# A change to a kernel

A Trainium2 kernel in raw Bass. Each change is traced through the code before it is run; then its result is given, and at the end why.

## The inputs

From the reference program:

~~~python
kernel_name = 'mk_decoder_postln_d1_seqx_r4_9c9e71'
~~~

The reference program's inputs, by name, type and shape:

~~~text
x: float32 [4, 512, 1024]
ctx_4096: float32 [4, 1601, 1024]
L0_attn_w_down: float32 [128, 1024]
L0_attn_b_down: float32 [128]
L0_attn_w_up: float32 [1024, 128]
L0_attn_b_up: float32 [1024]
L0_attn_gate1: float32 []
L0_attn_hy_in_w: float32 [552, 128]
L0_attn_hy_conv_w: float32 [288, 1, 7]
L0_attn_hy_conv_b: float32 [288]
L0_attn_hy_dt_bias: float32 [4]
L0_attn_hy_A_log: float32 [4]
L0_attn_hy_D: float32 [4]
L0_attn_hy_fcD_w: float32 [4, 256]
L0_attn_hy_norm_w: float32 [256]
L0_attn_hy_out_w: float32 [128, 256]
L0_xattn_Wq_d: float32 [1024, 128]
L0_xattn_W_qk: float32 [128, 1024]
L0_xattn_Wkv_d: float32 [1024, 64]
L0_xattn_Wv_u: float32 [64, 1024]
L0_ffn_gate_w: int32 [1024, 3584]
L0_ffn_gate_z: int32 [8, 3584]
L0_ffn_gate_s: float32 [8, 3584]
L0_ffn_up_w: int32 [1024, 3584]
L0_ffn_up_z: int32 [8, 3584]
L0_ffn_up_s: float32 [8, 3584]
L0_ffn_down_w: int32 [3584, 1024]
L0_ffn_down_z: int32 [28, 1024]
L0_ffn_down_s: float32 [28, 1024]
~~~

## The kernel

This version passes the check below. Parts that the changes do not touch are left out, as marked.

~~~python
import concourse.bass as bass
from concourse import mybir
from contextlib import ExitStack
F32 = mybir.dt.float32
F32R = mybir.dt.float32r
I32 = mybir.dt.int32
ALU = mybir.AluOpType
ACT = mybir.ActivationFunctionType
AX = mybir.AxisListType.X
P = 128
L, NB = 4, 512
TOK = L * NB
HID = 1024
KC = HID // P
QT = NB // P
NT = TOK // P
DM, DIN, DST, NH, HD, TAPS = 128, 256, 16, 4, 64, 7
CONV = DIN + 2 * DST
ZD = DIN + 2 * NH
RING = 4
INTER = 3584
NKV = 1601
LAT = 64
KCHUNK = [402, 400, 400, 399]
KSTART = [0, 402, 802, 1202]
CW = 402
CSTART = [0, 402, 804, NKV - CW]
NCH = L * len(CSTART)
CXR = 3
WINDOWS = (range(0, 3), range(3, 7), range(7, 8))
PAIR_BANK = (3, 4, 5, 3, 4, 5, 2, 3)
NXC = L * QT * CONV
NSZ = L * QT * DIN
KEYS_AT = 5
CN_STEPS = (6, 7)
NKT = -(-NKV // P)
KPAD = NKT * P
CN_TURNS = [range(0, 8), range(8, NKT)]
HEADS = 16
def keys_of(shared):
    out, at = {}, 0
    for name, n in (("kv", KPAD), ("wqk", HEADS * LAT), ("wv", HEADS * LAT),
                    ("wqs", 4 * LAT), ("cn", L * NKT * LAT)):
        out[name] = shared[:, at:at + n]
        at += n
    out["wqk"] = out["wqk"].rearrange("p (h e) -> p h e", e=LAT)
    out["wqs"] = out["wqs"].rearrange("p (j a e) -> p j a e", j=2, a=2)
    out["cn"] = out["cn"].rearrange("p (b t e) -> p b t e", b=L, e=LAT)
    return out
def mixer(nc, d, ctxT, wkv_in, wqd_in, wqk_in, wv_in, kvd, cq, ident, shared, x1):
    with ExitStack() as ctx:
        def sb(name, shape, dt=F32):
            return ctx.enter_context(nc.sbuf_tensor(name, shape, dt))
        def sem(name):
            return ctx.enter_context(nc.semaphore("a_" + name))
        T, V, S, G, Q = nc.tensor, nc.vector, nc.scalar, nc.gpsimd, nc.sync
        first, small = sem("first"), sem("small")
        xin, xres, stored = [sem("xin0"), sem("xin1")], [sem(f"xres{k}") for k in range(RING)], [sem(f"out{k}") for k in range(RING)]
        s_down, s_gelu, s_xmid = sem("down"), sem("gelu"), sem("xmid")
        s_clamp, s_aexp, s_gexp, s_ones, s_half, s_prep = (sem(n) for n in ("clamp", "aexp", "gexp", "ones", "half", "prep"))
        s_z, s_sz, s_dt = sem("z"), sem("sz"), sem("dt")
        s_abs, s_exp, s_ln, s_e1, s_decay_in, s_decay = (sem(n) for n in ("abs", "exp", "ln", "e1", "decay_in", "decay"))
# ... lines 63 to 119 left out
        ps = [ctx.enter_context(nc.psum_tensor(f"a_ps{k}", [P, 512], F32)) for k in range(8)]
# ... lines 121 to 126 left out
        MIXES = (3, 0, 1, 2)
        CHUNKS = [(l, b) for b in MIXES for l in reversed(range(L))]
        OUTS = MIXES
# ... lines 130 to 144 left out
            def residual(t):
                Q.dma_start(xr[:, t % RING, :], d["x"][t * P:(t + 1) * P, :]).then_inc(xres[t % RING], 16)
# ... lines 147 to 181 left out
            def channels_first(i, k):
                l, b = CHUNKS[k]
                T.wait_ge(s_xc, i * NT + k + 1)
                if k >= 2:
                    T.wait_ge(s_xst, i * NT + k - 1)
                else:
                    T.wait_ge(s_dt, (i + 1) * NT)
                for c in range(2):
                    ins = T.transpose(ps[k % 2][:, c * P:(c + 1) * P], xc[:, l, b, c * P:(c + 1) * P], ident[:, :])
                ins.then_inc(s_tr, 1)
            def x_fcd(i, k):
                l, b = CHUNKS[k]
                t = l * QT + b
                T.wait_ge(s_xst, i * NT + k + 1)
                for c in range(2):
                    ins = T.matmul(ps[2][:, t * NH:(t + 1) * NH], xst[:, c, t * P:(t + 1) * P], fcd[:, c, :],
                                   start=(c == 0), stop=(c == 1))
                return ins
            def context(window):
                for pair in WINDOWS[window]:
                    for j in (2 * pair, 2 * pair + 1):
                        T.wait_ge(s_cin[j % CXR], 16 * (j // CXR + 1))
                        for c in range(KC):
                            for z in range(2):
                                ins = T.matmul(ps[PAIR_BANK[pair]][z * LAT:(z + 1) * LAT, j % 2 * CW // 2:(j % 2 + 1) * CW // 2],
                                               wkv[:, c, :], cx[:, j % CXR, c, z * CW // 2:(z + 1) * CW // 2], start=(c == 0), stop=(c == KC - 1))
                        ins.then_inc(s_cmm, 1)
# ... lines 209 to 260 left out
            def up(t):
                if t >= 2:
                    T.wait_ge(s_res, 2 * (t - 1))
                for n in range(2):
                    ins = T.matmul(ps[2 * (t % 2) + n][:, :], u[:, t * P:(t + 1) * P], wup[:, n * 512:(n + 1) * 512],
                                   start=True, stop=True)
                ins.then_inc(s_up, 1)
            def turn_back(t):
                T.wait_ge(s_out, t + 1)
                for h in range(2):
                    if t:
                        T.wait_ge(s_xT, 2 * (t - 1) + h + 1)
                    for c in range(4):
                        ins = T.transpose(ps[4 + h][:, c * P:(c + 1) * P], xo[:, t % RING, (4 * h + c) * P:(4 * h + c + 1) * P], ident[:, :])
                    ins.then_inc(s_back, 1)
# ... lines 276 to 288 left out
            def turn_keys(k):
                T.wait_ge(s_kin, 32)
                T.wait_ge(s_pad, 1)
                if k:
                    T.wait_ge(s_cn, k)
                for t in CN_TURNS[k]:
                    ins = T.transpose(ps[7][:, (t - CN_TURNS[k][0]) * LAT:(t - CN_TURNS[k][0] + 1) * LAT],
                                      keys["kv"][0:LAT, t * P:(t + 1) * P], ident[0:LAT, 0:LAT])
                ins.then_inc(s_cnp, 1)
# ... lines 298 to 316 left out
            def keep_context(pair):
                S.wait_ge(s_cmm, 2 * pair + 2)
                if pair >= 2:
                    S.wait_ge(s_kvout[pair % 2], 64 * (pair // 2))
                S.copy(kv[:, pair % 2, :, :], ps[PAIR_BANK[pair]][:, 0:CW].rearrange("p (j k) -> p j k", j=2)).then_inc(s_cev, 1)
                S.wait_ge(s_cev, pair + 1)
                for j in (2 * pair, 2 * pair + 1):
                    for z in range(2):
                        seen = 4 * CW - NKV if j % 4 == 3 and z == 0 else 0
                        k0 = CSTART[j % 4] + z * CW // 2
                        S.dma_start(kvd[j // 4, :, k0 + seen:k0 + CW // 2],
                                    kv[z * LAT:(z + 1) * LAT, pair % 2, j % 2, seen:CW // 2]).then_inc(s_kvout[pair % 2], 16)
# ... lines 329 to 340 left out
                def channels_first(k):
                    l, b = CHUNKS[k]
                    t = l * QT + b
                    S.wait_ge(s_tr, i * NT + k + 1)
                    S.copy(xst[:, :, t * P:(t + 1) * P],
                           ps[k % 2][:, 0:2 * P].rearrange("p (c k) -> p c k", c=2)).then_inc(s_xst, 1)
# ... lines 347 to 353 left out
                def rms_norm(n):
                    b = OUTS[n]
                    S.wait_ge(s_yz, i * QT + n + 1)
                    for l in range(L):
                        ins = S.activation(sz[:, l, b, :], y[:, l, b, :], ACT.Square, accum_out=ss[:, b * L + l:b * L + l + 1])
                    ins.then_inc(s_sq, 1)
                    S.wait_ge(s_mean, i * QT + n + 1)
                    S.activation(rs[:, b * L:(b + 1) * L], rs[:, b * L:(b + 1) * L], ACT.Sqrt).then_inc(s_root, 1)
                def project_out(n):
                    b = OUTS[n]
                    if n == 0:
                        S.wait_ge(s_fcd, i + 1)
                    for z in range(2):
                        S.wait_ge(s_turn, i * 2 * QT + 2 * n + z + 1)
                        S.copy(xst_v[:, :, 2 * z:2 * z + 2, b, :],
                               ps[z][:, :].rearrange("p (c l k) -> p c l k", c=2, l=2)).then_inc(s_turned, 1)
                    S.wait_ge(s_proj, i * QT + n + 1)
                    S.copy(by_group(u[:, :])[:, :, b, :], ps[6 + n % 2][:, :].rearrange("p (l k) -> p l k", l=L)).then_inc(s_u, 1)
# ... lines 372 to 386 left out
            def std(t):
                S.wait_ge(s_var, t + 1)
                S.activation(rstd[:, t % RING:t % RING + 1], rstd[:, t % RING:t % RING + 1], ACT.Sqrt).then_inc(s_std, 1)
            def normalise(t):
                r = t % RING
                if t >= RING:
                    S.wait_ge(stored[r], 16 * (t // RING))
                S.wait_ge(s_nmr, t + 1)
                S.activation(xo[:, r, :], xr[:, r, :], ACT.Identity, bias=nmr[:, r:r + 1], scale=rstd[:, r:r + 1]).then_inc(s_out, 1)
                S.wait_ge(s_out, t + 1)
                S.dma_start(x1[t * P:(t + 1) * P, :], xo[:, r, :]).then_inc(stored[r], 16)
            def keep_turned(t):
                if t >= 2:
                    S.wait_ge(s_lat, t - 1)
                for h in range(2):
                    S.wait_ge(s_back, 2 * t + h + 1)
                    S.copy(xT[:, t % 2, 4 * h:4 * h + 4, :], ps[4 + h][:, :].rearrange("p (c k) -> p c k", c=4)).then_inc(s_xT, 1)
            def keep_latent(b):
                S.wait_ge(s_lat, QT * (b + 1))
                S.copy(cq[:, b * NB:(b + 1) * NB], ps[6 + b % 2][:, :]).then_inc(s_cq, 1)
            def keep_keys(k):
                S.wait_ge(s_cnp, k + 1)
                chunk = CN_TURNS[k]
                S.copy(keys["cn"][:, 0, chunk[0]:chunk[-1] + 1, :],
                       ps[7][:, 0:len(chunk) * LAT].rearrange("p (t e) -> p t e", e=LAT)).then_inc(s_cn, 1)
# ... lines 412 to 423 left out
        def vector():
            n = 0
            def own(ins):
                nonlocal n
                n += 1
                ins.then_inc(s_own, 1)
# ... lines 430 to 450 left out
            for i in range(2):
# ... lines 452 to 489 left out
                for t in range(L):
                    for lo, hi, i_c, half in ((0, t, t - 1, 0), (t + 1, L, t + 1, 1)):
                        for s in range(lo, hi):
                            V.tensor_tensor(mm[:, :, t, s, :], gg[:, :, i_c, s].unsqueeze(2).broadcast_to([P, QT, NH]),
                                            dt[:, s, :, half * NH:(half + 1) * NH], ALU.mult)
                V.wait_ge(s_fcd, i + 1)
                for t in range(L):
# ... lines 497 to 501 left out
                V.wait_ge(s_decay, i + 1)
                for t, s, r, half in ((2, 0, 1, 0), (3, 1, 2, 0), (3, 0, 1, 0), (1, 3, 2, 1), (0, 2, 1, 1), (0, 3, 1, 1)):
                    ins = V.tensor_tensor(mm[:, :, t, s, :], mm[:, :, t, s, :], da[:, r, :, half * NH:(half + 1) * NH], ALU.mult)
                own(ins)
                V.wait_ge(s_own, n)
                for t, s, r, half in ((3, 0, 2, 0), (0, 3, 2, 1)):
                    ins = V.tensor_tensor(mm[:, :, t, s, :], mm[:, :, t, s, :], da[:, r, :, half * NH:(half + 1) * NH], ALU.mult)
                ins.then_inc(s_weights, 1)
                V.wait_ge(s_weights, i + 1)
# ... lines 511 to 521 left out
                    V.tensor_tensor(y[:, :, b, :], y[:, :, b, :], sz[:, :, b, :], ALU.mult).then_inc(s_yz, 1)
                def rms_norm(k):
                    b = OUTS[k]
                    r = slice(b * L, (b + 1) * L)
                    V.wait_ge(s_sq, i * QT + k + 1)
                    V.tensor_scalar(rs[:, r], ss[:, r], 1.0 / DIN, 1e-5, ALU.mult, ALU.add).then_inc(s_mean, 1)
                    V.wait_ge(s_root, i * QT + k + 1)
                    own(V.reciprocal(rs[:, r], rs[:, r]))
                    V.wait_ge(s_own, n)
                    V.tensor_tensor(y[:, :, b, :], y[:, :, b, :], rs[:, r].unsqueeze(2).broadcast_to([P, L, DIN]),
                                    ALU.mult).then_inc(s_normed, 1)
                mix(OUTS[0])
                for k in range(1, QT):
                    mix(OUTS[k])
                    rms_norm(k - 1)
                rms_norm(QT - 1)
            V.wait_ge(s_u, 2 * QT)
            own(V.tensor_scalar(xmid[:, :], xmid[:, :], gates[:, 0:1], None, ALU.mult))
            V.wait_ge(s_own, n)
            V.scalar_tensor_tensor(out=u[:, :], in0=u[:, :], scalar=gates[:, 1:2], in1=xmid[:, :],
                                   op0=ALU.mult, op1=ALU.add).then_inc(s_mix, 1)
            def project(t):
                nonlocal n
                r = t % RING
                V.wait_ge(s_bup, t + 1)
                V.wait_ge(s_up, t + 1)
                for k in range(2):
                    sl = slice(k * 512, (k + 1) * 512)
                    V.scalar_tensor_tensor(out=xr[:, r, sl], in0=xr[:, r, sl], scalar=2.0, in1=ps[2 * (t % 2) + k][:, :],
                                           op0=ALU.mult, op1=ALU.add).then_inc(s_res, 1)
                for k in range(2):
                    V.wait_ge(s_res, 2 * t + k + 1)
                    own(V.bn_stats(stats[:, r, k, :], xr[:, r, k * 512:(k + 1) * 512]))
                V.wait_ge(s_own, n)
                if t >= RING:
                    V.wait_ge(s_out, t - RING + 1)
                own(V.bn_aggr(mv[:, r, :], stats[:, r, :, :].rearrange("p a b -> p (a b)")))
                V.wait_ge(s_own, n)
                V.tensor_scalar(rstd[:, r:r + 1], mv[:, r, 1:2], 1e-5, None, ALU.add).then_inc(s_var, 1)
            def normalise(t):
                r = t % RING
                V.wait_ge(s_std, t + 1)
                own(V.reciprocal(rstd[:, r:r + 1], rstd[:, r:r + 1]))
                V.wait_ge(s_own, n)
                V.tensor_scalar(nmr[:, r:r + 1], mv[:, r, 0:1], rstd[:, r:r + 1], -1.0,
                                ALU.mult, ALU.mult).then_inc(s_nmr, 1)
            for t in range(NT):
                project(t)
                if t:
                    normalise(t - 1)
            normalise(NT - 1)
        def gpsimd():
            G.wait_ge(s_half, 1)
            def first_weights():
                G.wait_ge(s_mix, 1)
                G.memset(keys["kv"][:, NKV:KPAD], 0.0).then_inc(s_pad, 1)
                G.wait_ge(s_early, 32)
                G.tensor_copy(keys["wqs"][:, 0, :, :], keys["wqk"][:, 0:1, :].broadcast_to([P, 2, LAT]))
            for t in range(NT):
                if t == KEYS_AT:
                    first_weights()
                G.wait_ge(xres[t % RING], 16 * (t // RING + 1))
                G.tensor_tensor(xr[:, t % RING, :], xr[:, t % RING, :], bup[:, :], ALU.add).then_inc(s_bup, 1)
        sync()
        tensor()
        scalar()
        vector()
        gpsimd()
        nc.all_engine_barrier()
NHEAD = L * HEADS
UNITS = QT
PAIRS = 2 * NHEAD
SCOL = [110, 512, 1136, 1536]
SIDE = [(110, 912, 0, 802), (1136, 1935, 802, NKV)]
GROUPS = [4, 4, 4, 1]
TURNS = [(0, 0), (0, 1), (0, 2), (1, 0), (1, 1), (1, 2), (0, 3)]
BY_ACT = [(0, 2, 3, 6), (0, 3, 6)]
BY_DVE = [(1, 4, 5), (1, 2, 4, 5)]
CN_AT = {(3, 2): (1, 0), (4, 2): (1, 1), (6, 2): (2, 0), (7, 2): (2, 1), (10, 2): (3, 0), (11, 2): (3, 1)}
NBLK = INTER // P
BLOCKS = [(n, j) for j in range(NBLK) for n in "gud"]
PER_BATCH = len(BLOCKS) // L
LN_AT = 2
def heads_blocks(g):
    b, h = g // HEADS, g % HEADS
    return range(b * PER_BATCH + min(2 * h, PER_BATCH), b * PER_BATCH + min(2 * h + 2, PER_BATCH))
def ring_events():
    out = [("project", 0, 0)]
    for g in range(NHEAD + 1):
        for q in range(UNITS):
            if q == 0 and g:
                out += [("turn", 2 * g - 1, e) for e in (3, 4, 5, 6)]
            elif g < NHEAD and q:
                out += [("turn", 2 * g + (q - 1) // 2, e) for e in {1: (0, 1, 2), 2: (3, 4, 5, 6), 3: (0, 1, 2)}[q]]
            if q == 1 and g % 2 and g < NHEAD - 1:
                out.insert(-1, ("project", g + 1, 0))
            if q == 3 and g and g % 2 == 0:
                out.append(("output", g // 2 - 1, 0))
            if (g, q) in CN_AT:
                out.append(("cn", *CN_AT[g, q]))
    return out
def attention(nc, d, kvd, cq, ident, shared, raw, wint, x1, x2):
    with ExitStack() as ctx:
        def sb(name, shape, dt=F32):
            return ctx.enter_context(nc.sbuf_tensor(name, shape, dt))
        def sem(name):
            return ctx.enter_context(nc.semaphore("b_" + name))
        T, V, S, G, Q = nc.tensor, nc.vector, nc.scalar, nc.gpsimd, nc.sync
        kin = [sem(f"kin{b}") for b in range(L)]
        yin, stored = [sem("yin0"), sem("yin1")], [sem("stored0"), sem("stored1")]
        s_zero, s_kh0, s_kl0, s_kh, s_kl = (sem(n) for n in ("zero", "kh0", "kl0", "kh", "kl"))
        s_cnp, s_cn = sem("cn_ps"), sem("cn")
        s_q, s_qh, s_ql = sem("q"), sem("qh"), sem("ql")
        s_sa, s_sb, s_ma, s_mb, s_nm, s_ex = (sem(n) for n in ("sa", "sb", "max_a", "max_b", "nm", "ex"))
        s_tr, s_pa, s_pd, s_pv, s_ot = (sem(n) for n in ("tr", "p_act", "p_dve", "pv", "ot"))
        s_sm, s_rd, s_oc, s_op, s_yo, s_ya = (sem(n) for n in ("sm", "rd", "ot_copy", "out_ps", "yo", "ya"))
        s_own, s_var, s_std, s_nmr, s_norm = sem("vector_own"), sem("var"), sem("std"), sem("nmr"), sem("norm")
        s_rin, s_sub, s_cast = [sem("raw0"), sem("raw1")], sem("sub"), sem("cast")
        s_wout = [sem("wint0"), sem("wint1")]
        keys = keys_of(shared)
        wqk, wv, cn = (keys[n] for n in ("wqk", "wv", "cn"))
        y = [sb(f"b_y{j}", [P, QT, HID]) for j in range(2)]
        kvs = [keys["kv"], sb("b_kv1", [P, KPAD])]
        kh = [sb(f"b_kh{j}", [P, KPAD], F32R) for j in range(2)]
        kl = [sb(f"b_kl{j}", [P, KPAD], F32R) for j in range(2)]
        qs = [sb(f"b_qs{j}", [P, 2, NB], F32R) for j in range(2)]
        pr_all = sb("b_pr", [P, UNITS * KPAD])
        pt_all = sb("b_pt", [P, 2 * NKT * 2 * P])
        ot = sb("b_ot", [P, NB])
        yo = sb("b_yo", [P, 2, QT, 2 * LAT])
        rw = [sb(f"b_rw{j}", [P, HID], I32) for j in range(2)]
        rz = [sb(f"b_rz{j}", [P, HID], I32) for j in range(2)]
        mx = sb("b_mx", [P, 2])
        nm = sb("b_nm", [P, 2])
        den = sb("b_den", [P, 2, QT, 2])
        rd = sb("b_rd", [P, 2, QT])
        stats = sb("b_stats", [P, QT, 2, 6])
        mv = sb("b_mv", [P, QT, 2])
        rstd = sb("b_rstd", [P, QT])
        nmr = sb("b_nmr", [P, QT])
        sc = ctx.enter_context(nc.psum_tensor("b_sc", [P, 4 * 512], F32))
        tp = [ctx.enter_context(nc.psum_tensor(f"b_tp{k}", [P, 512], F32)) for k in range(3)]
        po = ctx.enter_context(nc.psum_tensor("b_po", [P, 512], F32))
        pr = [pr_all[:, q * KPAD:(q + 1) * KPAD] for q in range(UNITS)]
        pt = [pt_all[:, j * NKT * 2 * P:(j + 1) * NKT * 2 * P].rearrange("p (t e) -> p t e", t=NKT) for j in range(2)]
        x1_v = x1.rearrange("(b q p) f -> b p q f", b=L, p=P)
        x2_v = x2.rearrange("(b q p) f -> b p q f", b=L, p=P)
        EVENTS = ring_events()
        AT = {ev: n for n, ev in enumerate(EVENTS)}
        PER_HEAD = [len(BY_ACT[0]) + len(BY_ACT[1]), len(BY_DVE[0]) + len(BY_DVE[1])]
        def bank(ev):
            return tp[AT[ev] % 3]
        def copied(eng, pi, e):
            s = pi % 2
            if e in BY_ACT[s]:
                eng.wait_ge(s_pa, pi // 2 * PER_HEAD[0] + s * len(BY_ACT[0]) + BY_ACT[s].index(e) + 1)
            else:
                eng.wait_ge(s_pd, pi // 2 * PER_HEAD[1] + s * len(BY_DVE[0]) + BY_DVE[s].index(e) + 1)
        def bank_free(eng, ev):
            if AT[ev] >= 3:
                kind, g, e = EVENTS[AT[ev] - 3]
                if kind == "turn":
                    copied(eng, g, e)
                elif kind == "project":
                    eng.wait_ge(s_ql, g + 2)
                elif kind == "cn":
                    eng.wait_ge(s_cn, 2 * (g - 1) + e + 1)
                else:
                    eng.wait_ge(s_yo, g + 1)
        def sync():
            def load(i):
                if i < len(BLOCKS):
                    n, j = BLOCKS[i]
                    if i >= 2:
                        Q.wait_ge(s_wout[i % 2], 16 * (i // 2))
                    Q.dma_start(rw[i % 2][:, :], raw[n + "w"][j, :, :]).then_inc(s_rin[i % 2], 16)
                    Q.dma_start(rz[i % 2][:, :], raw[n + "z"][j:j + 1, :].broadcast_to([P, HID])).then_inc(s_rin[i % 2], 16)
            def block(i):
                n, j = BLOCKS[i]
                Q.wait_ge(s_cast, i + 1)
                Q.dma_start(wint[n][j, :, :], rw[i % 2][:, :].bitcast(F32)).then_inc(s_wout[i % 2], 16)
                load(i + 2)
            def batch_out(b):
                Q.wait_ge(s_norm, QT * (b + 1))
                Q.dma_start(x2_v[b, :, :, :], y[b % 2][:, :, :]).then_inc(stored[b % 2], 16)
                if b + 2 < L:
                    Q.wait_ge(stored[b % 2], 16)
                    load_residual(b + 2)
            def load_residual(b):
                Q.dma_start(y[b % 2][:, :, :], x1_v[b, :, :, :]).then_inc(yin[b % 2], 16)
            def load_keys(b):
                for z in range(2):
                    Q.dma_start(kvs[b % 2][z * LAT:(z + 1) * LAT, 0:NKV], kvd[b, :, :]).then_inc(kin[b], 16)
# ... lines 715 to 721 left out
            for b in range(L):
                for i in range(b * PER_BATCH, (b + 1) * PER_BATCH):
                    block(i)
                    if i == 8:
                        Q.wait_ge(s_kl, 1)
                        Q.wait_ge(s_cnp, 2)
                        load_keys(3)
                    if b and i == b * PER_BATCH + PER_BATCH - 4:
                        batch_out(b - 1)
            batch_out(L - 1)
            for k in range(2):
                Q.wait_ge(stored[k], 16 * L // 2)
                Q.wait_ge(s_wout[k], 16 * len(BLOCKS) // 2)
        def tensor():
            def turn_latent(b, k):
                ev = ("cn", b, k)
                T.wait_ge(kin[b], 32)
                bank_free(T, ev)
                chunk = CN_TURNS[k]
                for t in chunk:
                    ins = T.transpose(bank(ev)[:, (t - chunk[0]) * LAT:(t - chunk[0] + 1) * LAT],
                                      kvs[b % 2][0:LAT, t * P:(t + 1) * P], ident[0:LAT, 0:LAT])
                ins.then_inc(s_cnp, 1)
            def project(g):
                ev = ("project", g, 0)
                bank_free(T, ev)
                b, h = g // HEADS, g % HEADS
                T.matmul(bank(ev)[:, :], wqk[:, h:h + 2, :].rearrange("p a e -> p (a e)"), cq[:, b * NB:(b + 1) * NB],
                         start=True, stop=True).then_inc(s_q, 1)
            def scores(g, q):
                u, b = g * UNITS + q, g // HEADS
                for half in range(2):
                    if u:
                        T.wait_ge(s_ex, 2 * u - 1 + half)
                    else:
                        T.wait_ge(s_kl0, half + 1)
                    for n in (2 * half, 2 * half + 1):
                        w = KCHUNK[n] + KCHUNK[n] % 2
                        for z, k in enumerate((kh, kl)):
                            ins = T.matmul(sc[:, SCOL[n]:SCOL[n] + w], qs[g // 2 % 2][:, g % 2, q * P:(q + 1) * P],
                                           k[b % 2][:, KSTART[n]:KSTART[n] + w], start=(z == 0), stop=(z == 1))
                    ins.then_inc(s_sb if half else s_sa, 1)
            def turn(pi, e):
                ev = ("turn", pi, e)
                z, k = TURNS[e]
                bank_free(T, ev)
                u = 2 * pi + z
                T.wait_ge(s_ex, 2 * (2 * pi + 1) + 2 if k == 3 else 2 * u + 1 + (k > 0))
                n = 0
                for z in ((0, 1) if k == 3 else (z,)):
                    for c in range(4 * k, 4 * k + GROUPS[k]):
                        ins = T.transpose(bank(ev)[:, n * P:(n + 1) * P], pr[(2 * pi + z) % UNITS][:, c * P:(c + 1) * P], ident[:, :])
                        n += 1
                ins.then_inc(s_tr, 1)
            def weigh(pi, part):
                b, s = pi // 2 // HEADS, pi % 2
                if part == 0:
                    if pi >= 2:
                        T.wait_ge(s_ot, pi // 2)
                    copied(T, pi, 6)
                    copied(T, pi, 5)
                    if b and pi // 2 % HEADS == 0 and s == 0:
                        T.wait_ge(s_cn, 2 * b)
                for t in (range(0, 7), range(7, NKT))[part]:
                    z = t % 2
                    ins = T.matmul(po[z * LAT:(z + 1) * LAT, s * 256:(s + 1) * 256], cn[:, b, t, :], pt[s][:, t, :],
                                   start=(t < 2), stop=(t >= NKT - 2))
                if part == 1:
                    ins.then_inc(s_pv, 1)
            def output(j):
                ev = ("output", j, 0)
                T.wait_ge(s_ot, 2 * j + 2)
                bank_free(T, ev)
                n = j % (HEADS // 2)
                for q in range(QT):
                    ins = T.matmul(bank(ev)[:, q * P:(q + 1) * P], ot[:, q * P:(q + 1) * P],
                                   wv[:, n * P:(n + 1) * P], start=True, stop=True)
                ins.then_inc(s_op, 1)
            project(0)
            for g in range(NHEAD + 1):
                for q in range(UNITS):
                    if g < NHEAD:
                        if q == 0:
                            T.wait_ge(s_ql, g + 1)
                            if g == 0:
                                T.wait_ge(s_zero, 2)
                            elif g % HEADS == 0:
                                T.wait_ge(s_kl, g // HEADS)
                        scores(g, q)
                    if q == 0 and g:
                        for e in (3, 4, 5, 6):
                            turn(2 * g - 1, e)
                        weigh(2 * g - 2, 1)
                    if q == 1 and g < NHEAD:
                        turn(2 * g, 0)
                        turn(2 * g, 1)
                        if g % 2 and g < NHEAD - 1:
                            project(g + 1)
                        turn(2 * g, 2)
                    if q == 1:
                        if g:
                            weigh(2 * g - 1, 0)
                    if q == 2:
                        if g < NHEAD:
                            for e in (3, 4, 5, 6):
                                turn(2 * g, e)
                        if (g, q) in CN_AT:
                            turn_latent(*CN_AT[g, q])
                        if g:
                            weigh(2 * g - 1, 1)
                    if q == 3:
                        if g < NHEAD:
                            for e in (0, 1, 2):
                                turn(2 * g + 1, e)
                        if g and g % 2 == 0:
                            output(g // 2 - 1)
                        if g < NHEAD:
                            weigh(2 * g, 0)
        def scalar():
            for half, (lo, hi, k0, k1) in enumerate(SIDE):
                S.copy(kh[0][:, k0:k1], kvs[0][:, k0:k1]).then_inc(s_kh0, 1)
            def project(g):
                ps = bank(("project", g, 0))
                S.wait_ge(s_q, g // 2 + 1)
                S.copy(qs[g // 2 % 2][0:LAT, 0, :], ps[0:LAT, :]).then_inc(s_qh, 1)
                S.copy(qs[g // 2 % 2][LAT:P, 1, :], ps[LAT:P, :]).then_inc(s_qh, 1)
            def turn(pi, e):
                z, k = TURNS[e]
                if e not in BY_ACT[pi % 2]:
                    return
                ev = ("turn", pi, e)
                S.wait_ge(s_tr, 7 * pi + e + 1)
                if e == 0 and pi >= 2:
                    S.wait_ge(s_pv, pi - 1)
                if k == 3:
                    S.copy(pt[pi % 2][:, 12, :], bank(ev)[:, 0:2 * P]).then_inc(s_pa, 1)
                else:
                    S.copy(pt[pi % 2][:, 4 * k:4 * k + 4, z * P:(z + 1) * P],
                           bank(ev)[:, :].rearrange("p (t e) -> p t e", e=P)).then_inc(s_pa, 1)
            def out_latent(g):
                S.wait_ge(s_pv, 2 * g + 2)
                if g >= 2 and g % 2 == 0:
                    S.wait_ge(s_op, g // 2)
                S.copy(ot[g % 2 * LAT:(g % 2 + 1) * LAT, :], po[0:LAT, :]).then_inc(s_oc, 1)
            def std(b):
                S.wait_ge(s_var, b + 1)
                S.activation(rstd[:, :], rstd[:, :], ACT.Sqrt).then_inc(s_std, 1)
            project(0)
            for g in range(NHEAD + 1):
                for q in range(UNITS):
                    u = g * UNITS + q
                    late = {0: (2 * g - 1, 3, (6,)), 1: (2 * g, 0, (2,)), 2: (2 * g, 3, (6,)), 3: (2 * g + 1, 0, ())}[q]
                    pi, e, rest = late
                    if 0 <= pi < PAIRS and (g < NHEAD or q == 0):
                        turn(pi, e)
                    if g < NHEAD:
                        if q == 0 and g >= 2:
                            S.wait_ge(s_rd, g - 1)
                        if u >= UNITS:
                            S.wait_ge(s_tr, 7 * ((u - UNITS) // 2) + 7)
                        S.wait_ge(s_nm, u + 1)
                        for half, (lo, hi, k0, k1) in enumerate(SIDE):
                            S.activation(pr[q][:, k0:k1], sc[:, lo:hi], ACT.Exp, bias=nm[:, u % 2:u % 2 + 1],
                                         scale=0.125, accum_out=den[:, g % 2, q, half:half + 1]).then_inc(s_ex, 1)
                    if q == 1 and g % 2 and g < NHEAD - 1:
                        project(g + 1)
                    if 0 <= pi < PAIRS and (g < NHEAD or q == 0):
                        for e in rest:
                            turn(pi, e)
                    if q == 2 and g:
                        out_latent(g - 1)
                    if q == 3 and g % HEADS == LN_AT + 2 and g > HEADS:
                        std(g // HEADS - 1)
            std(L - 1)
            for k in range(QT):
                S.wait_ge(s_nmr, L)
                if k % 2:
                    S.activation(y[1][:, k, :], y[1][:, k, :], ACT.Identity, bias=nmr[:, k:k + 1], scale=rstd[:, k:k + 1]).then_inc(s_norm, 1)
        def vector():
            own = 0
            for t in (kh[0], kl[0], kh[1], kl[1]):
                ins = V.memset(t[:, NKV:KPAD].bitcast(F32), 0.0)
            ins.then_inc(s_zero, 1)
            def low_keys(half):
                at = (slice(None), slice(*SIDE[half][2:]))
                V.wait_ge(s_kh0, half + 1)
                V.tensor_tensor(kl[0][at], kvs[0][at], kh[0][at].bitcast(F32), ALU.subtract).then_inc(s_kl0, 1)
            def keep_latent(b, k):
                chunk = CN_TURNS[k]
                V.wait_ge(s_cnp, 2 * (b - 1) + k + 1)
                V.tensor_copy(cn[:, b, chunk[0]:chunk[-1] + 1, :],
                              bank(("cn", b, k))[:, 0:len(chunk) * LAT].rearrange("p (t e) -> p t e", e=LAT)).then_inc(s_cn, 1)
            def project(g):
                ps = bank(("project", g, 0))
                q = qs[g // 2 % 2]
                V.wait_ge(s_qh, g + 1)
                V.tensor_tensor(q[LAT:P, 0, :], ps[0:LAT, :], q[0:LAT, 0, :].bitcast(F32), ALU.subtract).then_inc(s_ql, 1)
                V.wait_ge(s_qh, g + 2)
                V.tensor_tensor(q[0:LAT, 1, :], ps[LAT:P, :], q[LAT:P, 1, :].bitcast(F32), ALU.subtract).then_inc(s_ql, 1)
            def turn(pi, e):
                z, k = TURNS[e]
                if e not in BY_DVE[pi % 2]:
                    return
                V.wait_ge(s_tr, 7 * pi + e + 1)
                if e == 1 and pi >= 2:
                    V.wait_ge(s_pv, pi - 1)
                V.tensor_copy(pt[pi % 2][:, 4 * k:4 * k + 4, z * P:(z + 1) * P],
                              bank(("turn", pi, e))[:, :].rearrange("p (t e) -> p t e", e=P)).then_inc(s_pd, 1)
            def sums(g):
                V.wait_ge(s_ex, (g + 1) * UNITS * 2)
                if g >= 2 and g % 2 == 0:
                    V.wait_ge(s_yo, g // 2)
                V.tensor_tensor(rd[:, g % 2, :], den[:, g % 2, :, 0], den[:, g % 2, :, 1], ALU.add).then_inc(s_sm, 1)
                V.wait_ge(s_sm, g + 1)
                V.reciprocal(rd[:, g % 2, :], rd[:, g % 2, :]).then_inc(s_rd, 1)
            def out_latent(g):
                V.wait_ge(s_oc, g + 1)
                h = slice(g % 2 * LAT, (g % 2 + 1) * LAT)
                V.tensor_tensor(ot[h, :], po[LAT:P, :], ot[h, :], ALU.add).then_inc(s_ot, 1)
            def output(j):
                V.wait_ge(s_op, j + 1)
                V.wait_ge(s_rd, 2 * j + 2)
                if j >= 2:
                    V.wait_ge(s_ya, j - 1)
                V.tensor_tensor(yo[:, j % 2, :, :].rearrange("p q (h e) -> p q h e", h=2),
                                bank(("output", j, 0))[:, :].rearrange("p (q h e) -> p q h e", q=QT, h=2),
                                rd[:, :, :].rearrange("p h q -> p q h").unsqueeze(3).broadcast_to([P, QT, 2, LAT]), ALU.mult).then_inc(s_yo, 1)
            def statistics(b, q, c):
                nonlocal own
                if q == 0 and c == 0:
                    V.wait_ge(s_ya, HEADS // 2 * (b + 1))
                V.bn_stats(stats[:, q, c, :], y[b % 2][:, q, c * 512:(c + 1) * 512]).then_inc(s_own, 1)
                own += 1
            def variance(b):
                nonlocal own
                V.wait_ge(s_own, own)
                for q in range(QT):
                    ins = V.bn_aggr(mv[:, q, :], stats[:, q, :, :].rearrange("p a b -> p (a b)"))
                ins.then_inc(s_own, 1)
                own += 1
                V.wait_ge(s_own, own)
                V.tensor_scalar(rstd[:, :], mv[:, :, 1], 1e-5, None, ALU.add).then_inc(s_var, 1)
            def factors(b):
                nonlocal own
                V.wait_ge(s_std, b + 1)
                V.reciprocal(rstd[:, :], rstd[:, :]).then_inc(s_own, 1)
                own += 1
                V.wait_ge(s_own, own)
                V.scalar_tensor_tensor(out=nmr[:, :], in0=mv[:, :, 0], scalar=-1.0, in1=rstd[:, :],
                                       op0=ALU.mult, op1=ALU.mult).then_inc(s_nmr, 1)
            def norm_piece(g, q):
                b, h = g // HEADS - 1, g % HEADS
                if b < 0:
                    return
                if LN_AT <= h < LN_AT + 2:
                    statistics(b, 2 * (h - LN_AT) + q // 2, q % 2)
                elif h == LN_AT + 2 and q == 1:
                    variance(b)
                elif h == LN_AT + 3 and q == 1:
                    factors(b)
            low_keys(0)
            project(0)
            low_keys(1)
            V.memset(kvs[1][:, NKV:KPAD], 0.0)
            for q in range(UNITS):
                ins = V.memset(pr[q][:, NKV:KPAD], 0.0)
            ins.then_inc(s_zero, 1)
            for g in range(NHEAD + 1):
                for q in range(UNITS):
                    u = g * UNITS + q
                    if g < NHEAD:
                        if u:
                            V.wait_ge(s_nm, u)
                        for half, (lo, hi, k0, k1) in enumerate(SIDE):
                            V.wait_ge(s_sb if half else s_sa, u + 1)
                            V.tensor_reduce(mx[:, half:half + 1], sc[:, lo:hi], AX, ALU.max).then_inc(s_mb if half else s_ma, 1)
                        if u >= 2:
                            V.wait_ge(s_ex, 2 * (u - 1))
                        V.wait_ge(s_mb, u + 1)
                        V.tensor_scalar(nm[:, u % 2:u % 2 + 1], mx[:, 0:1], mx[:, 1:2], -0.125, ALU.max, ALU.mult).then_inc(s_nm, 1)
                    pi, es = {0: (2 * g - 1, (4, 5)), 1: (2 * g, (1,)), 2: (2 * g, (4, 5)), 3: (2 * g + 1, (1, 2))}[q]
                    if 0 <= pi < PAIRS and (g < NHEAD or q == 0):
                        for e in es:
                            turn(pi, e)
                    if (g, q) in CN_AT:
                        keep_latent(*CN_AT[g, q])
                    if q == 0 and g:
                        sums(g - 1)
                    if q == 1 and g % 2 and g < NHEAD - 1:
                        project(g + 1)
                    if q == 2 and g:
                        out_latent(g - 1)
                    if q == 3 and g and g % 2 == 0:
                        output(g // 2 - 1)
                    if g < NHEAD:
                        norm_piece(g, q)
            for q in range(QT):
                for c in range(2):
                    statistics(L - 1, q, c)
            variance(L - 1)
            factors(L - 1)
            V.wait_ge(s_nmr, L)
            for k in (0, 2):
                V.tensor_scalar(y[1][:, k, :], y[1][:, k, :], rstd[:, k:k + 1], nmr[:, k:k + 1], ALU.mult, ALU.add).then_inc(s_norm, 1)
        def gpsimd():
            def split_keys(b):
                if b >= 2:
                    G.wait_ge(s_sb, UNITS * HEADS * (b - 1))
                G.wait_ge(kin[b], 32)
                G.tensor_copy(kh[b % 2][:, 0:NKV], kvs[b % 2][:, 0:NKV]).then_inc(s_kh, 1)
                G.wait_ge(s_kh, b)
                G.tensor_tensor(kl[b % 2][:, 0:NKV], kvs[b % 2][:, 0:NKV], kh[b % 2][:, 0:NKV].bitcast(F32), ALU.subtract).then_inc(s_kl, 1)
            def output(j):
                b, h = 2 * j // HEADS, 2 * j % HEADS
                if h == 0:
                    G.wait_ge(yin[b % 2], 16 * (b // 2 + 1))
                G.wait_ge(s_yo, j + 1)
                yh = y[b % 2][:, :, h * LAT:(h + 2) * LAT]
                G.tensor_tensor(yh, yh, yo[:, j % 2, :, :], ALU.add).then_inc(s_ya, 1)
            def normalise(b):
                G.wait_ge(s_nmr, b + 1)
                for k in range(QT):
                    G.tensor_scalar(y[b % 2][:, k, :], y[b % 2][:, k, :], rstd[:, k:k + 1], nmr[:, k:k + 1],
                                    ALU.mult, ALU.add).then_inc(s_norm, 1)
            def prepare(i):
                G.wait_ge(s_rin[i % 2], 32 * (i // 2 + 1))
                G.tensor_tensor(rw[i % 2][:, :], rw[i % 2][:, :], rz[i % 2][:, :], ALU.subtract).then_inc(s_sub, 1)
                G.wait_ge(s_sub, i + 1)
                G.tensor_copy(rw[i % 2][:, :].bitcast(F32R), rw[i % 2][:, :]).then_inc(s_cast, 1)
            G.wait_ge(s_zero, 2)
            split_keys(1)
            for g in range(NHEAD):
                if g and g % 2 == 0:
                    output(g // 2 - 1)
                if g % HEADS == LN_AT + 4 and g > HEADS:
                    normalise(g // HEADS - 1)
                if g % HEADS == 1 and 1 <= g // HEADS <= 2:
                    split_keys(g // HEADS + 1)
                for i in heads_blocks(g):
                    prepare(i)
            output(NHEAD // 2 - 1)
        sync()
        tensor()
        scalar()
        vector()
        gpsimd()
        nc.all_engine_barrier()
NI = INTER // P
HALF = TOK // 2
HT = HALF // P
NB2 = HALF // 512
XR = 4
STEPS = [(x, lag) for x, lag in zip(
    "u0 d6 g4 u1 d7 g5 u2 d0 g6 u3 g7 d1 g0 d2 u4 g1 d3 u5 g2 d4 u6 g3 d5 u7".split(),
    (0, 3, 1, 0, 3, 1, 0, 2, 1, 0, 1, 2, 0, 2, 0, 0, 2, 0, 0, 2, 0, 0, 2, 0))]
PERIODS = NI + 3
KEPT = 4
ADDED = [f"{n}{k}" for n in "ug" for k in range(1, KEPT)]
EVICTED = [f"{n}{k}" for n in "ug" for k in range(KEPT)]
def ffn(nc, d, wint, x2, y_out):
    with ExitStack() as ctx:
        def sb(name, shape, dt=F32):
            return ctx.enter_context(nc.sbuf_tensor(name, shape, dt))
        def sem(name):
            return ctx.enter_context(nc.semaphore("c_" + name))
        T, V, S, G, Q = nc.tensor, nc.vector, nc.scalar, nc.gpsimd, nc.sync
        small = sem("small")
        xin, stored = [sem(f"xin{k}") for k in range(XR)], [sem(f"out{k}") for k in range(XR)]
        s_w = {n: [sem(f"w_{n}{k}") for k in range(2)] for n in "gud"}
        s_p = {n: sem("p_" + n) for n in "gud"}
        s_a = {n: sem("a_" + n) for n in "gud"}
        s_e, s_add, s_silu, s_h, s_hh, s_hl = (sem(n) for n in ("evicted", "added", "silu", "h", "hh", "hl"))
        s_turn, s_xh, s_xl, s_acc_v, s_acc_g = (sem(n) for n in ("turn", "xh", "xl", "acc_v", "acc_g"))
        s_back, s_own, s_var, s_std, s_nmr, s_out = (sem(n) for n in ("back", "vector_own", "var", "std", "nmr", "normalised"))
        ident = sb("c_ident", [P, P])
        sd = sb("c_sd", [P, KC, NI])
        sgu = sb("c_sgu", [P, 2 * KC, NI])
        xs = sb("c_xs", [P, XR, HID])
        xh = sb("c_xh", [P, KC, HALF], F32R)
        xl = sb("c_xl", [P, KC, HALF], F32R)
        acc = sb("c_acc", [P, KC, HALF])
        w = {n: [sb(f"c_{n}w_int{j}", [P, HID], F32R) for j in range(2)] for n in "gud"}
        part = {n: [sb(f"c_sum_{n}{j}", [P, HALF]) for j in range(2)] for n in "gu"}
        scaled = [sb(f"c_scaled{j}", [P, HALF]) for j in range(2)]
        sg = sb("c_sg", [P, HALF])
        h = sb("c_h", [P, HALF])
        hh = [sb(f"c_hh{j}", [P, HALF], F32R) for j in range(2)]
        hl = [sb(f"c_hl{j}", [P, HALF], F32R) for j in range(2)]
        stats = sb("c_stats", [P, XR, 2, 6])
        mv = sb("c_mv", [P, XR, 2])
        rstd = sb("c_rstd", [P, XR])
        nmr = sb("c_nmr", [P, XR])
        pair = [ctx.enter_context(nc.psum_tensor(f"c_ps{k}", [P, HALF], F32)) for k in range(4)]
        x2_v = x2.rearrange("(f t p) n -> f t p n", f=2, p=P)
        out_v = y_out.rearrange("(f t p) n -> f t p n", f=2, p=P)
        SEQ = [[(p, x, p - lag) for p in range(PERIODS) for x, lag in STEPS if 0 <= p - lag < NI] for f in range(2)]
        SLOT = {(x, j): n for n, (p, x, j) in enumerate(SEQ[0])}
        def consumed(eng, f, x, j):
            n, k = x[0], int(x[1])
            t = f * NI + j
            if x in EVICTED:
                eng.wait_ge(s_e, t * len(EVICTED) + EVICTED.index(x) + 1)
            elif n == "d":
                eng.wait_ge(s_a[n], t * KC + k + 1)
            else:
                eng.wait_ge(s_a[n], t * (KC - KEPT) + k - KEPT + 1)
        def scale(x, j):
            n, k = x[0], int(x[1])
            return sd[:, k, j:j + 1] if n == "d" else sgu[:, "gu".index(n) * KC + k, j:j + 1]
        def sync():
            Q.dma_start(ident[:, :], d["ident"]).then_inc(small, 16)
            Q.dma_start(sd[:, :, :], d["sd"]).then_inc(small, 16)
            Q.dma_start(sgu[:, :, :], d["gus"]).then_inc(small, 16)
            def load(n, t):
                if t < 2 * NI:
                    if t >= 2:
                        Q.wait_ge(s_p[n], (t - 1) * KC)
                    Q.dma_start(w[n][t % 2][:, :].bitcast(F32), wint[n][t % NI, :, :]).then_inc(s_w[n][t % 2], 16)
            for f in range(2):
                for t in range(HT):
                    if t >= XR:
                        Q.wait_ge(s_turn, 2 * (f * HT + t - XR + 1))
                    elif f:
                        Q.wait_ge(stored[t % XR], 16 * (HT // XR))
                    Q.dma_start(xs[:, t % XR, :], x2_v[f, t]).then_inc(xin[t % XR], 16)
                if f == 0:
# ... lines 1148 to 1203 left out
        def scalar():
            S.wait_ge(small, 48)
            def evict(f, x, j):
                n, k = x[0], int(x[1])
                t = f * NI + j
                if k == 0:
                    if t >= 2:
                        S.wait_ge(s_silu if n == "g" else s_h, t - 1)
                    dst = part[n][t % 2]
                else:
                    m = t * len(ADDED) + ADDED.index(x)
                    if m >= 2:
                        S.wait_ge(s_add, m - 1)
                    dst = scaled[m % 2]
                S.wait_ge(s_p[n], t * KC + k + 1)
                S.activation(dst[:, :], pair[SLOT[x, j] % 4][:, :], ACT.Identity, scale=scale(x, j)).then_inc(s_e, 1)
            def silu(f, j):
                t = f * NI + j
                if t:
                    S.wait_ge(s_h, t)
                S.wait_ge(s_a["g"], (t + 1) * (KC - KEPT))
                S.activation(sg[:, :], part["g"][t % 2][:, :], ACT.Silu).then_inc(s_silu, 1)
            def high(f, j):
                t = f * NI + j
                if t >= 2:
                    S.wait_ge(s_p["d"], (t - 1) * KC)
                S.wait_ge(s_h, t + 1)
                S.copy(hh[t % 2][:, :], h[:, :]).then_inc(s_hh, 1)
            for f in range(2):
                for k in range(2 * HT):
                    t, g = k // 2, k % 2
                    S.wait_ge(s_turn, f * 2 * HT + k + 1)
                    S.copy(xh[:, 4 * g:4 * g + 4, t * P:(t + 1) * P],
                           pair[k % 4][:, 0:512].rearrange("p (c k) -> p c k", c=4)).then_inc(s_xh, 1)
                for p in range(PERIODS):
                    for x, lag in STEPS:
                        if x in EVICTED and p < NI:
                            evict(f, x, p)
                        if x == "g7" and 0 <= p - 1 < NI:
                            silu(f, p - 1)
                        if x == "g1" and 0 <= p - 1 < NI:
                            high(f, p - 1)
                for t in range(HT + 1):
                    if t < HT:
                        S.wait_ge(s_var, f * HT + t + 1)
                        S.activation(rstd[:, t % XR:t % XR + 1], rstd[:, t % XR:t % XR + 1], ACT.Sqrt).then_inc(s_std, 1)
                    if t:
                        r = (t - 1) % XR
                        if t > XR:
                            S.wait_ge(stored[r], 16 * (f * (HT // XR) + (t - 1) // XR))
                        S.wait_ge(s_nmr, f * HT + t)
                        S.activation(xs[:, r, :], pair[r][:, :], ACT.Identity, bias=nmr[:, r:r + 1],
                                     scale=rstd[:, r:r + 1]).then_inc(s_out, 1)
# ... lines 1257 to 1314 left out
            def add(f, x, j):
                n, k = x[0], int(x[1])
                t = f * NI + j
                m = t * len(ADDED) + ADDED.index(x)
                total = part[n][t % 2][:, :]
                if k > 1:
                    G.wait_ge(s_add, m)
                G.wait_ge(s_e, t * len(EVICTED) + EVICTED.index(x) + 1)
                G.tensor_tensor(total, total, scaled[m % 2][:, :], ALU.add).then_inc(s_add, 1)
            def hidden(f, j):
                t = f * NI + j
                if t:
                    G.wait_ge(s_hl, t)
                    G.wait_ge(s_hh, t)
                G.wait_ge(s_silu, t + 1)
                G.wait_ge(s_a["u"], (t + 1) * (KC - KEPT))
                G.tensor_tensor(h[:, :], sg[:, :], part["u"][t % 2][:, :], ALU.mult).then_inc(s_h, 1)
            def low(f, j):
                t = f * NI + j
                if t >= 2:
                    G.wait_ge(s_p["d"], (t - 1) * KC)
                G.wait_ge(s_hh, t + 1)
                G.tensor_tensor(hl[t % 2][:, :], h[:, :], hh[t % 2][:, :].bitcast(F32), ALU.subtract).then_inc(s_hl, 1)
# ... lines 1338 to 1356 left out
def network(nc, d, out):
    x1 = nc.dram_tensor("x1", [TOK, HID], F32).ap()
    x2 = nc.dram_tensor("x2", [TOK, HID], F32).ap()
    kvd = nc.dram_tensor("kvd", [L, LAT, NKV], F32).ap()
    wint = {n: nc.dram_tensor("wint_" + n, [INTER // P, P, HID], F32).ap() for n in "gud"}
    raw = {n + z: d["c_" + n + z] for n in "gud" for z in "wz"}
    with nc.sbuf_tensor("cq", [P, TOK], F32) as cq, nc.sbuf_tensor("ident", [P, P], F32) as ident, \
            nc.sbuf_tensor("shared", [P, NXC + 2 * NSZ], F32) as shared:
        mixer(nc, {k[2:]: v for k, v in d.items() if k[:2] == "a_"}, d["b_ctxT"], d["b_wkv"], d["b_wqd"],
              d["b_wqk"], d["b_wv"], kvd, cq, ident, shared, x1)
        attention(nc, {k[2:]: v for k, v in d.items() if k[:2] == "b_"}, kvd, cq, ident, shared, raw, wint, x1, x2)
    ffn(nc, {k[2:]: v for k, v in d.items() if k[:2] == "c_"}, wint, x2, out)
# ... lines 1369 to 1405 left out
def kernel(**inputs):
# ... lines 1407 to 1410 left out
    for name, a in layouts(inputs).items():
        arrays[f"in_{name}"] = a
        d[name] = nc.dram_tensor(f"in_{name}", a.shape, mybir.dt.from_np(a.dtype), kind="ExternalInput").ap()
    for k in "abc":
        d[f"{k}_ident"] = d["ident"]
    out = nc.dram_tensor("out_0_dram", (TOK, HID), F32, kind="ExternalOutput").ap()
# ... lines 1417 to 1420 left out
~~~

## The check

Each version is built for the chip and then run in the instruction-level simulator with its race detector on. The run must end, and the outputs must be finite and agree with the reference within bounds. A version can fail by a data race, a semaphore race, a deadlock, NaN or inf, wrong values, a read of memory that it has not written, or a refusal by the build. The simulator fills memory that was never written with NaN and refuses most reads of bytes that still belong to an earlier tile.

## Change 1, to the kernel above

~~~diff
--- before.py
+++ after.py
@@ -611,14 +611,15 @@
         for q in range(UNITS):
             if q == 0 and g:
                 out += [("turn", 2 * g - 1, e) for e in (3, 4, 5, 6)]
+                if g % 2 and g >= 3:
+                    out.append(("output", (g - 3) // 2, 0))
             elif g < NHEAD and q:
                 out += [("turn", 2 * g + (q - 1) // 2, e) for e in {1: (0, 1, 2), 2: (3, 4, 5, 6), 3: (0, 1, 2)}[q]]
             if q == 1 and g % 2 and g < NHEAD - 1:
                 out.insert(-1, ("project", g + 1, 0))
-            if q == 3 and g and g % 2 == 0:
-                out.append(("output", g // 2 - 1, 0))
             if (g, q) in CN_AT:
                 out.append(("cn", *CN_AT[g, q]))
+    out.append(("output", NHEAD // 2 - 1, 0))
     return out
 def attention(nc, d, kvd, cq, ident, shared, raw, wint, x1, x2):
     with ExitStack() as ctx:
@@ -811,6 +812,8 @@
                     if q == 0 and g:
                         for e in (3, 4, 5, 6):
                             turn(2 * g - 1, e)
+                        if g % 2 and g >= 3:
+                            output((g - 3) // 2)
                         weigh(2 * g - 2, 1)
                     if q == 1 and g < NHEAD:
                         turn(2 * g, 0)
@@ -833,10 +836,9 @@
                         if g < NHEAD:
                             for e in (0, 1, 2):
                                 turn(2 * g + 1, e)
-                        if g and g % 2 == 0:
-                            output(g // 2 - 1)
                         if g < NHEAD:
                             weigh(2 * g, 0)
+            output(NHEAD // 2 - 1)
         def scalar():
             for half, (lo, hi, k0, k1) in enumerate(SIDE):
                 S.copy(kh[0][:, k0:k1], kvs[0][:, k0:k1]).then_inc(s_kh0, 1)
@@ -993,6 +995,8 @@
                         if u:
                             V.wait_ge(s_nm, u)
                         for half, (lo, hi, k0, k1) in enumerate(SIDE):
+                            if half and q == 3 and g:
+                                out_latent(g - 1)
                             V.wait_ge(s_sb if half else s_sa, u + 1)
                             V.tensor_reduce(mx[:, half:half + 1], sc[:, lo:hi], AX, ALU.max).then_inc(s_mb if half else s_ma, 1)
                         if u >= 2:
@@ -1009,12 +1013,12 @@
                         sums(g - 1)
                     if q == 1 and g % 2 and g < NHEAD - 1:
                         project(g + 1)
-                    if q == 2 and g:
-                        out_latent(g - 1)
-                    if q == 3 and g and g % 2 == 0:
-                        output(g // 2 - 1)
+                    if q == 0 and g % 2 and g >= 3:
+                        output((g - 3) // 2)
                     if g < NHEAD:
                         norm_piece(g, q)
+            out_latent(NHEAD - 1)
+            output(NHEAD // 2 - 1)
             for q in range(QT):
                 for c in range(2):
                     statistics(L - 1, q, c)
@@ -1051,8 +1055,8 @@
             G.wait_ge(s_zero, 2)
             split_keys(1)
             for g in range(NHEAD):
-                if g and g % 2 == 0:
-                    output(g // 2 - 1)
+                if g % 2 and g >= 3:
+                    output((g - 3) // 2)
                 if g % HEADS == LN_AT + 4 and g > HEADS:
                     normalise(g // HEADS - 1)
                 if g % HEADS == 1 and 1 <= g // HEADS <= 2:
~~~

### Trace

1. The diff, hunk by hunk.
- `ring_events`: the event `("output", j, 0)` leaves (even g, q = 3) for (odd g >= 3, q = 0), after turns 3 to 6. The last output, j = 31, is appended at the end. This touches the rotation of banks `tp[0..2]`.
- `tensor`, q = 0: `output((g - 3) // 2)` goes between the turns and `weigh(2 * g - 2, 1)`. It touches `ot`, a `tp` bank, `s_ot` and `s_op`.
- `tensor`, q = 3: the old call goes, and `output(31)` follows the loop.
- `vector`, reduction loop: `out_latent(g - 1)` moves from the end of (g, 2) to between the two halves of (g, 3). It touches `po`, `ot`, `s_oc` and `s_ot`.
- `vector`, tail of the body: the old `out_latent` and `output` calls go. `output((g - 3) // 2)` comes at q = 0, and the last `out_latent(63)` and `output(31)` follow the loop. It touches `yo`, `rd`, `s_yo`, `s_op`, `s_rd` and `s_ya`.
- `gpsimd`: `output` moves from even g to odd g >= 3. It touches `y`, `yo`, `s_yo` and `s_ya`.

2. Ring order against tensor order. At g = 3, q = 0 the list gives turns (5,3), (5,4), (5,5), (5,6), then output 0. The tensor loop issues `turn(2 * g - 1, e)` for the same four and then `output(0)`. At q = 1 `out.insert(-1, ...)` still puts the project event before turn 2, as the tensor code does. At g = 63 the output is j = 30. At g = 64 only turns (127, 3..6) are listed, then output 31, which the tensor engine issues after `weigh(127, 1)`. The indices 0 to 31 each occur once, so the lists agree.

3. Bank reuse for the moved output. For output 0 the event three places back is turn (5, 4). Is that copied by a queue that can get there? `BY_DVE[1] = (1, 2, 4, 5)` assigns it to Vector, whose (3, 0) body calls `turn(5, 4)` first among its turns. Nothing later on Vector is needed for that copy. The tensor wait closes.

4. `out_latent` at its new place. At V (g, 3) it waits `s_oc >= g`, raised by Scalar at (g, 2) after `s_pv >= 2g`. That count comes from `weigh(2 * g - 1, 1)` at T (g, 2), before `scores(g, 3)`. Can it block the half-1 reduction for ever? The scores' half 1 waits only on exponentials of unit u - 1, which Scalar issues before its `out_latent`. For g = 1, T (1, 3) later reaches `weigh(2, 0)`, which waits `s_ot >= 1`, and V (1, 3) supplies it with nothing owed in return. No cycle here.

5. `po` and `ot` under the move. `weigh(2g, 0)`, the first to overwrite columns 0:256 of `po`, waits `s_ot >= g`, so it follows the Vector read. The Scalar read precedes Vector's through `s_oc`, so the two engines do not meet in that bank; the Trainium skill's PSUM page counts even two reads there as a collision. Scalar's next write of the low half of `ot`, `out_latent(2)` at S (3, 2), waits `s_op >= 1`, raised by T (3, 0). Ordered.

6. Vector's new `output` beside its neighbours. In the body of (g, 0) the order is now: reductions, `nm`, `turn(2g - 1, 4)`, `turn(2g - 1, 5)`, then

   `if q == 0 and g: sums(g - 1)`

   and only after it

   `if q == 0 and g % 2 and g >= 3: output((g - 3) // 2)`.

   `sums` carries `if g >= 2 and g % 2 == 0: V.wait_ge(s_yo, g // 2)`, which guards `rd` from being overwritten before the output reads it. Does that count exist when it is wanted?

7. First trips by hand, with h the argument of `sums`.
- g = 1: `sums(0)`, h < 2, no wait on `s_yo`.
- g = 2: `sums(1)`, h is odd, no wait. No output is called in this pass any more; before the change V (2, 3) ran `output(0)` and brought `s_yo` to 1.
- g = 3, q = 0: `sums(2)` waits `s_ex >= 24`, which the exponentials of units 0 to 11 meet, then `s_yo >= 1`.

   At that point `s_yo` is 0. Its only increment in `attention` is `.then_inc(s_yo, 1)` on the multiply inside Vector's own `output(j)`. The first call of that function is the one two statements below `sums(2)` in the same pass. GpSimd and the tensor engine only wait on `s_yo`.

8. Can another order rescue it? The wait and the increment sit on one queue, Vector's, in program order, and the Trainium skill's PSUM page calls the Vector queue strict FIFO. The multiply cannot be reached while the earlier wait stands, so `s_yo` stays 0 on every schedule. The general trip repeats it: `sums(2k)` at V (2k + 1, 0) wants `s_yo >= k`, while `output(k - 1)` comes later in that same body.

9. What stops with it. Vector has already posted `s_nm` = 13 and the copies of turns (5, 4) and (5, 5). Scalar can do the exponentials of unit 12, and the tensor engine can finish `output(0)` and raise `s_op` to 1. `scores(3, 1)` can be issued, but unit 13 needs `s_nm >= 14`, which Vector never gives. Scalar stops there, the tensor engine stops on `s_ex`, and GpSimd's `output(0)` at g = 3 stops at `s_yo >= 1`. The block never reaches its barrier.

10. The remaining places. GpSimd's `output(30)` at g = 63 and the trailing `output(31)` keep the sequence 0 to 31, and `normalise` at h = 6 still follows the output of the previous batch's last heads at h = 1. No operand or shape is new, and no buffer has grown.

11. Weighing. The ring, the banks, `po` and `ot` close. The self-wait on `s_yo` at g = 3 does not, and it holds on every schedule, before any output is complete. The forecast is a deadlock, with Vector standing at `sums(2)`.

Verdict before the run: it deadlocks (chance of passing: 2 in 100).

### Result

The version deadlocked.

~~~text
DeadlockException: Deadlock detected!
simulate(): machine quiescent with 31 timeline(s) still parked — deadlock:
  core 0 I-13387: parked on SemWait { wait: SyncWait { sync_type: semaphore, id: 194, ant_name: Some("b_nm"), wait_mode: sem_ge_imm, wait_value: Some(14), wait_reg: None }, receive_overhead_ns: 8 }
  core 0 I-15831: parked on SemWait { wait: SyncWait { sync_type: semaphore, id: 205, ant_name: Some("b_yo"), wait_mode: sem_ge_imm, wait_value: Some(1), wait_reg: None }, receive_overhead_ns: 7 }
  core 0 I-19524: parked on SemWait { wait: SyncWait { sync_type: semaphore, id: 205, ant_name: Some("b_yo"), wait_mode: sem_ge_imm, wait_value: Some(1), wait_reg: None }, receive_overhead_ns: 35 }
[cut]
~~~

## Trying a fix

Step 7 found it. The message fits: `b_yo` parked at 1 twice, with Vector's `sums(2)` and GpSimd's `output(0)` the likely pair, and `b_nm` at 14, Scalar's unit 13. The list is cut. Vector's `output` must precede `sums` in each body.

~~~diff
--- before.py
+++ after.py
@@ -1010,10 +1010,10 @@
                     if (g, q) in CN_AT:
                         keep_latent(*CN_AT[g, q])
+                    if q == 0 and g % 2 and g >= 3:
+                        output((g - 3) // 2)
                     if q == 0 and g:
                         sums(g - 1)
                     if q == 1 and g % 2 and g < NHEAD - 1:
                         project(g + 1)
-                    if q == 0 and g % 2 and g >= 3:
-                        output((g - 3) // 2)
                     if g < NHEAD:
                         norm_piece(g, q)
~~~

`output(k - 1)` now raises `s_yo` to k before `sums(2k)` waits for it. It needs `s_rd` >= 2k, given by `sums(2k - 1)` one head earlier, and `s_op` >= k, for which the tensor engine needs only copies and exponentials already released. `s_ya` lags two outputs, and the last output follows `sums(63)`. The remaining risk is a hidden fault around the moved `out_latent`; its counts close when recounted. Chance of passing: 92 in 100.

The patched version passed the check.

The run confirms that the moved call clears the deadlock and that the rest of change 1 holds in the simulator; the patched version was not run on a chip. It is a cure: the wait on `s_yo` stays, and the change is kept whole. `sums` now follows the multiply, an order that `rd` needs. The forecast's "only copies and exponentials" omits `T.wait_ge(s_ot, 2 * j + 2)`, which for j = 0 `out_latent(1)` meets at V (2, 3).

## Why change 1 failed

A count that only a later instruction of the same in-order queue can raise never comes. The calls come from the code, and the strict FIFO of the Vector queue from the Trainium skill's PSUM page. Before the change, `output(0)` ran at g = 2, q = 3, a pass ahead of `sums(2)`, so the count was raised before the wait. By the same rule a chip would hang too (not run).

The trace in hindsight. The forecast of a deadlock was right. Step 7 decided it, and step 8 ruled out another order.

One clause of step 9 is false: "the tensor engine stops on `s_ex`". After unit 12 `s_ex` is 26, which meets `scores(3, 1)`, `turn(6, 0)` and `turn(6, 1)`, whose needs are at most 26. The next call is `project(4)`. Three events before it in the ring stands output 0, so `bank_free` waits `s_yo >= 1`, and there the tensor engine stops.

Step 5's aside on a collision is too broad for these two reads: Scalar reads partitions 0 to 63 of `po` and Vector reads 64 to 127, which are different quadrants. The order that the step finds through `s_oc` is true.

The passing run of the patched version agrees with what steps 2 to 5 and 10 found closed. Step 7's "only increment" passes over lines 715 to 721 of `attention`, which are left out; the parked waits on `b_yo` at 1 bear it out.

To carry over. When a producer call is moved later on an in-order queue, list every wait on its semaphore earlier on that same queue, and check for each trip that the wanted count can be raised without anything later on that queue.
